# A change to a kernel

A Trainium2 kernel in raw Bass. Each change is traced through the code before it is run; then its result is given, and at the end why.

## The inputs

From the reference program:

~~~python
kernel_name = 'mk_hybrid_d2_jaxref_r8_120c12'
~~~

The reference program's inputs, by name, type and shape:

~~~text
L0_attn_a_x: float32 [16, 256, 128]
L0_attn_a_conv1_w: float32 [512, 1, 5]
L0_attn_a_conv1_b: float32 [512]
L0_attn_a_conv2_w: float32 [128, 4, 5]
L0_attn_a_conv2_b: float32 [128]
L0_attn_a_ln0_g: float32 [128]
L0_attn_a_ln0_b: float32 [128]
L0_attn_a_Wq: float32 [4, 128, 128]
L0_attn_a_bq: float32 [4, 128]
L0_attn_a_Wk: float32 [4, 128, 128]
L0_attn_a_bk: float32 [4, 128]
L0_attn_a_Wv: float32 [4, 128, 128]
L0_attn_a_bv: float32 [4, 128]
L0_attn_a_lnA_g: float32 [4, 128]
L0_attn_a_lnA_b: float32 [4, 128]
L0_attn_a_W1: float32 [128, 512]
L0_attn_a_b1: float32 [512]
L0_attn_a_W2: float32 [512, 128]
L0_attn_a_b2: float32 [128]
L0_attn_a_ln2_g: float32 [128]
L0_attn_a_ln2_b: float32 [128]
L0_attn_b_w_qkv: float32 [384, 128]
L0_attn_b_w_proj: float32 [128, 128]
L0_ffn_router_w: float32 [8, 128]
L0_ffn_router_b: float32 [8]
L0_ffn_expert_w: float32 [8, 128, 128]
L0_ffn_expert_b: float32 [8, 128]
L1_attn_a_Wqkv: float32 [128, 384]
L1_attn_a_bqkv: float32 [384]
L1_attn_a_Wo: float32 [128, 128]
L1_attn_a_bo: float32 [128]
L1_attn_b_Wqkv: float32 [384, 128]
L1_attn_b_bqkv: float32 [384]
L1_attn_b_Wo: float32 [128, 128]
L1_attn_b_bo: float32 [128]
L1_attn_b_wq: float32 [8]
L1_attn_b_wk: float32 [8]
L1_ffn_gamma: float32 [128]
L1_ffn_beta: float32 [128]
L1_ffn_Wr: float32 [128, 8]
L1_ffn_br: float32 [8]
L1_ffn_W1: float32 [8, 128, 512]
L1_ffn_b1: float32 [8, 512]
L1_ffn_W2: float32 [8, 512, 128]
L1_ffn_b2: float32 [8, 128]
~~~

## The kernel

This version passes the check below. Parts that the changes do not touch are left out, as marked.

~~~python
from collections import namedtuple
from contextlib import ExitStack
import numpy as np
import concourse.bass as bass
from concourse import mybir
F32 = mybir.dt.float32
BF16 = mybir.dt.bfloat16
U32 = mybir.dt.uint32
I32 = mybir.dt.int32
ALU = mybir.AluOpType
ACT = mybir.ActivationFunctionType
AX = mybir.AxisListType
P = 128
B = 16
N = 256
NT = N // P
C = 128
NH = 16
HD = C // NH
RW = 32
# ... lines 21 to 23 left out
MULT = 4
FF = 512
FJ = FF // P
E = 8
# ... lines 28 to 31 left out
PARTS = 2
HALF = B * NT // PARTS
SLOTS = 2 * P
MOST = HALF * P // SLOTS
TILES = 2 * MOST + E - 1
GY = 6
ROWS = TILES * SLOTS
GR = 4
GROUPS = HALF // GR
def semaphores(nc, ctx, prefix, names):
    sems = {n: nc.alloc_semaphore(f"{prefix}_{n}") for n in names.split()}
    def clear():
# ... lines 44 to 47 left out
def finished(eng, sem, n):
    if isinstance(n, int) and n < 0:
        return
    eng.wait_ge(sem, n + 1)
# ... lines 52 to 56 left out
def turn(nc, out, in_, ident):
    return nc.tensor.matmul(out, lhsT=in_, rhs=ident, start=True, stop=True, is_transpose=True)
def spread(ap, n):
    return ap.unsqueeze(len(ap.shape)).broadcast_to([*ap.shape, n])
def column(t, l):
    return t[:, :].rearrange("p (l o) -> p l o", o=1)[:, l, :]
def conv_phase(nc, g):
    U = 2
# ... lines 65 to 68 left out
    GC = 16
    NG = C // GC
    SH = TAPS + 1
    KR = SH * GC + 1
    QG = P // RW
    SETS = NG // QG
    RING = 3
    with ExitStack() as ctx:
        s = semaphores(nc, ctx, "cv", "x_first x_rest w later zero w1 w2 stats1 mv1 ve1 nm1 rstd1 shift1 out1 rt rT kept im0 im1 im2 "
                                      "c1 gl cy ys yt stats2 mv2 ve2 rstd2 out2 unt h")
        def sb(name, shape, dt=F32):
            return ctx.enter_context(nc.sbuf_tensor("cv_" + name, shape, dt))
# ... lines 81 to 87 left out
        wr = sb("wr", [P, NG, RW])
# ... lines 89 to 98 left out
        ys = sb("ys", [P, SETS, U, M2])
# ... lines 100 to 103 left out
        HT, ident, PS = g["HT"], g["ident"], g["PS"]
        shelf = [nc.dram_tensor(f"turned{k}", (C, NT * SPAN), F32, kind="Internal").ap() for k in range(2)]
        kept = [t.rearrange("(g c) (t x) -> c g t x", c=GC, t=NT) for t in shelf]
# ... lines 107 to 120 left out
        def _(sp):
# ... lines 122 to 129 left out
            for i in range(steps):
# ... lines 131 to 137 left out
                for k in range(SH):
                    at, par = divmod(k, NT)
# ... lines 140 to 185 left out
        def _(v):
# ... lines 187 to 218 left out
                v.tensor_copy(ys[:, :, :, :].rearrange("p s u m -> p (s u m)"), bank_y).then_inc(s["ys"], 1)
            def stats2(i):
                v.wait_ge(s["yt"], i + 1)
                finished(v, s["mv2"], i - 1)
                for u in range(U):
                    for t in range(NT):
                        at = (u * NT + t) * C
# ... lines 226 to 259 left out
        def _(pe):
            pe.wait_ge(s["w"], first)
            def turn_r(i):
                pe.wait_ge(s["out1"], i + 1)
                finished(pe, s["rT"], i - 1)
                for t in range(NT):
                    for u in range(U):
                        at = (t * U + u) * M2
# ... lines 268 to 301 left out
            def turn_back(i):
                pe.wait_ge(s["out2"], i + 1)
                finished(pe, s["h"], i - 1)
                for u in range(U):
                    for t in range(NT):
                        at = (u * NT + t) * M2
# ... lines 308 to 324 left out
        def _(act):
            act.preload_act_table_set("gelu_and_others")
            act.wait_ge(s["x_first"], 16)
            def normed1(i):
# ... lines 329 to 332 left out
                for u in range(U):
                    for t in range(NT):
                        k = u * NT + t
                        last = act.activation(r1[:, i % 2, u, t, :], xp[:, i * U + u, t, :], ACT.Identity,
                                              bias=shift[:, k:k + 1], scale=rstd[:, 0, k:k + 1])
                last.then_inc(s["out1"], 1)
            def hidden(i, k):
                act.wait_ge(s["zero"], 8)
                act.wait_ge(s["c1"], SETS * i + k + 1)
# ... lines 342 to 344 left out
            def save(i):
                act.wait_ge(s["unt"], i + 1)
                act.activation(hv[:, i], bank_b.rearrange("c (u p m) -> c u p m", u=U, p=NT), ACT.Identity,
                               bias=g["ln0_b"][:, 0:1], scale=g["ln0_g"][:, 0:1]).then_inc(s["h"], 1)
# ... lines 349 to 357 left out
def linear_phase(nc, g):
    U = 4
    K = B * L
    with ExitStack() as ctx:
        s = semaphores(nc, ctx, "la", "zero pkv pq kv q k qs ks kcs ksum kmean km kvm kvbd kv2 kv2s den dens z qc qsn out yz y "
                                      "stats mv ve nm rstd shift un unt h blank late rows")
        def sb(name, shape, dt=F32):
            return ctx.enter_context(nc.sbuf_tensor("la_" + name, shape, dt))
# ... lines 366 to 391 left out
        HT, ident, PS = g["HT"], g["ident"], g["PS"]
# ... lines 393 to 397 left out
        def rows(i, stored):
# ... lines 399 to 404 left out
        def _(sp):
            xd = g["x_dram"].rearrange("b (h p) c -> p b h c", p=P)
            sp.dma_start(g["X"][:, :, :, :], xd).then_inc(s["late"], 16)
            for dst, src in g["late_loads"]:
                sp.dma_start(dst, src).then_inc(s["late"], 16)
            sp.wait_ge(s["blank"], 1)
            for u in range(PARTS):
# ... lines 412 to 419 stand in the diff
            pool.memset(eps[:, :], LN_EPS_A).then_inc(s["zero"], 1)
            pool.memset(minus[:, :], -1.0).then_inc(s["zero"], 1)
            pool.memset(ones[:, :], 1.0).then_inc(s["zero"], 1)
            pool.wait_ge(s["zero"], 4)
            pool.memset(blank[:, :], 0.0).then_inc(s["blank"], 1)
            def root(i):
# ... lines 426 to 445 left out
        def _(v):
            def stats(i):
# ... lines 448 to 451 left out
                last.then_inc(s["stats"], 1)
            def aggr(i):
                u = i % U
                v.wait_ge(s["stats"], i + 1)
# ... lines 456 to 458 left out
            def take_kv(i):
                u = i % U
                bias = g["bkv"][:, layer(i), :].unsqueeze(1).broadcast_to([P, NT, 2 * C])
                v.wait_ge(s["pkv"], i + 1)
                v.tensor_tensor(kv[:, u], A[u].rearrange("p (h c) -> p h c", h=NT), bias, ALU.add).then_inc(s["kv"], 1)
# ... lines 464 to 484 left out
            def scaled(i):
# ... lines 486 to 488 left out
                v.tensor_tensor(y[:, u].rearrange("p h (n d) -> p (h n) d", d=HD),
                                A[u][:, 0:N].rearrange("p (n d) -> p n d", d=HD),
                                spread(z[:, u, :], HD), ALU.mult).then_inc(s["yz"], 1)
# ... lines 492 to 641 left out
def ffn_phase(nc, g):
    U = 2
    steps = B // U
    with ExitStack() as ctx:
        s = semaphores(nc, ctx, "ff", "zero fixed tick atick h0 up gl down y yt stats mv vareps rstd un ug ub x")
        def sb(name, shape, dt=F32):
            return ctx.enter_context(nc.sbuf_tensor("ff_" + name, shape, dt))
# ... lines 649 to 658 left out
        X, HT, ident, PS = g["X"], g["HT"], g["ident"], g["PS"]
        hv = HT[:, :, :].rearrange("p (i u) n -> p i u n", u=U)
        xv = X[:, :, :, :].rearrange("p (i u) h c -> p i u h c", u=U)
        up = [PS[:, 4 * u:4 * u + 2, :].rearrange("p b (j n) -> p (b j) n", n=N) for u in range(U)]
# ... lines 663 to 698 left out
                    v.scalar_tensor_tensor(out=y[:, u, :], in0=D[u][:, 0:N], scalar=g["b2"][:, 0:1],
                                           in1=h[:, par, u, :], op0=ALU.add, op1=ALU.add).then_inc(s["y"], 1)
# ... lines 701 to 775 left out
def moe0_phase(nc, g, name):
    U = 2
    steps = B // U
    EB = E // 2
# ... lines 780 to 782 left out
    with ExitStack() as ctx:
        s = semaphores(nc, ctx, name, "zero tick stats mv vareps rstd nm shift r rt rT lg lgb mx d eq rank best hot sum ex w ws wst "
                                      "wsT bias bx acc all side ptick part added")
        def sb(nm, shape, dt=F32):
            return ctx.enter_context(nc.sbuf_tensor(name + nm, shape, dt))
# ... lines 788 to 799 left out
        mx = sb("mx", [P, U, NT])
# ... lines 801 to 804 left out
        side = sb("side", [P, 2, EB, U, NT, C])
        X, ident, PS = g["X"], g["ident"], g["PS"]
        xv = X[:, :, :, :].rearrange("p (i u) h c -> p i u h c", u=U)
        T = [PS[:, 4 * u, :] for u in range(U)]
        R = [PS[:, 4 * u + 1, :] for u in range(U)]
# ... lines 810 to 854 left out
        def _(v):
# ... lines 856 to 865 left out
            def prepare(i, par, add_last_bias=lambda: None, beside=lambda k: None):
# ... lines 867 to 882 left out
                bias = g["rb0"][:, :].unsqueeze(1).broadcast_to([P, NT, E])
# ... lines 884 to 888 left out
                v.tensor_reduce(mt, lt, AX.X, ALU.max).then_inc(s["mx"], 1)
# ... lines 890 to 899 left out
                v.tensor_reduce(mt, ht, AX.X, ALU.max).then_inc(s["best"], 1)
# ... lines 901 to 950 left out
        def _(pe):
# ... lines 952 to 972 left out
            def prepare_bias(i):
# ... lines 974 to 978 left out
                last.then_inc(s["bias"], 1)
# ... lines 980 to 1007 left out
        def _(act):
# ... lines 1009 to 1036 left out
            def weigh(i, par, h):
                for u in range(U):
                    act.wait_ge(s["all"], ((i * NT + h) * 2 + 1) * U + u + 1)
                    for e in range(EB):
                        act.activation(side[:, par, e, u, h, :], Y[u][:, 1, e * C:(e + 1) * C], ACT.Copy,
                                       scale=hot[:, par, u, h, EB + e:EB + e + 1]).then_inc(s["side"], 1)
            def step(i, par, ahead):
# ... lines 1044 to 1049 left out
                weigh(i, par, 1)
                if ahead:
                    prepare_wsT(i + 1)
# ... lines 1053 to 1059 stand in the diff
    G = 4
    S = NH // G
    RING = 8
    KEYED = 3 * HD
    ROWS = KEYED + (2 if keep_max else 0)
    HN = NH // 2
    PAIRS = NH // 2
    normed = norm_eps is not None
# ... lines 1068 to 1096 left out
    SEG = 3 if causal else NT
    seg_len = P if causal else N
    with ExitStack() as ctx:
        s = semaphores(nc, ctx, name, "zero consts stats mv vareps rstd r rt rT qkv0 qkv1 raw0 raw sq ss sse ln root nwa "
# ... lines 1101 to 1104 left out
        def sb(nm, shape, dt=F32):
            return ctx.enter_context(nc.sbuf_tensor(name + nm, shape, dt))
# ... lines 1107 to 1124 left out
        mx = sb("mx", [P, NH, SEG])
# ... lines 1126 to 1134 left out
        X, ident, PS = g["X"], g["ident"], g["PS"]
# ... lines 1136 to 1138 left out
        if keep_max:
            MB = PS[:, 3:5, :]
# ... lines 1141 to 1159 left out
        if table:
            @block.sync
            def _(sp):
                sp.dma_start(g["wtab"][:, :, 0:FF + FJ], g["wtab_in"]).then_inc(s["vtab"], 16)
# ... lines 1164 to 1323 left out
        def _(v):
# ... lines 1325 to 1368 left out
            def prepare_hi(b):
# ... lines 1370 to 1372 left out
                for w in range(2):
                    rows = parts[:, b % 2, :, w, :, 0:KEYED].rearrange("p t n (k d) -> p t n k d", d=HD)
# ... lines 1375 to 1385 left out
            def prepare_max(b, j):
                v.wait_ge(s["top"], b * PAIRS + j + 1)
                bank = MB if b else MB0[j % 2]
# ... lines 1389 to 1477 left out
                v.scalar_tensor_tensor(out=x, in0=g["gy"][:, t % GY, 0, :], scalar=g["s1"][:, 1, t:t + 1], in1=x,
                                       op0=ALU.mult, op1=ALU.add).then_inc(s["tcm1"], 1)
                v.wait_ge(s["tcm1"], t + 1)
                v.scalar_tensor_tensor(out=x, in0=g["gy"][:, t % GY, 1, :], scalar=g["s2"][:, 1, t:t + 1], in1=x,
                                       op0=ALU.mult, op1=ALU.add).then_inc(s["tcm"], 1)
# ... lines 1483 to 1558 left out
        def _(pe):
# ... lines 1560 to 1583 left out
            def prepare_top(b, j):
# ... lines 1585 to 1588 left out
                bank = MB if b else MB0[j % 2]
                for t in range(NT):
                    keys = (t + 1) * P if causal else N
                    for i in range(2):
                        h = 2 * j + i
                        rows = slice(lane(h), lane(h) + KEYED)
# ... lines 1595 to 1604 left out
            def scores(b, j):
# ... lines 1606 to 1611 left out
                for t in range(NT):
                    lo = t * P if causal else 0
                    at = N if t else 0
                    for h in (2 * j, 2 * j + 1):
                        rows = slice(lane(h), lane(h) + ROWS)
# ... lines 1617 to 1621 left out
            def products(b, gg):
# ... lines 1623 to 1633 left out
                for t in range(NT):
                    lo = t * P if causal else 0
                    at = N if t else 0
# ... lines 1637 to 1828 left out
        def _(act):
            act.preload_act_table_set("natural_log_exp_and_others")
            def prepare_rT(b):
                act.wait_ge(s["rt"], b + 1)
                finished(act, s["qkv1"], b - 1)
                act.activation(rT[:, :], M0[:, 0:N], ACT.Copy).then_inc(s["rT"], 1)
            def prepare_root(b):
# ... lines 1836 to 1839 left out
                act.activation(rn[:, :, :], ln[:, :, :], ACT.Exp, scale=-0.5).then_inc(s["root"], 1)
# ... lines 1841 to 1844 left out
            def take_minus(b, half):
                act.wait_ge(s[("turn0", "turn1")[half]], b + 1)
                act.activation(qM[:, half * G // 2:(half + 1) * G // 2, :].rearrange("p g n -> p (g n)"),
                               M0.bitcast(BF16)[:, 0:G // 2 * N], ACT.Copy).then_inc(s[("qh0", "qh1")[half]], 1)
            def exps(b, h):
                act.wait_ge(s["sc"], b * NH + h + EXPS)
# ... lines 1851 to 1857 left out
            def complete_oT(b, half):
# ... lines 1859 to 1861 left out
                act.activation(oT[:, half * G // 2:(half + 1) * G // 2, :].rearrange("p g n -> p (g n)"), OB,
                               ACT.Copy).then_inc(s[("oT0", "oT1")[half]], 1)
            def complete_yT(b):
                act.wait_ge(s["yt"], b + 1)
                finished(act, s["proj"], b - 1)
                act.activation(yT[:, :], M0[:, 0:N], ACT.Copy).then_inc(s["yT"], 1)
# ... lines 1868 to 1914 left out
                prepare_root(0)
                take_k(0)
                prepare_rT(1)
# ... lines 1918 to 1927 stand in the diff
    half = sb("half", [P, GR])
    plus = sb("plus", [P, GR])
    minus = sb("minus", [P, GR])
    eps = sb("eps", [P, GR])
# ... lines 1932 to 1937 left out
    rstd2 = sb("rstd2", [P, U, HALF])
    nm = sb("nm", [P, U, HALF])
    scale1 = sb("scale1", [P, U, HALF])
# ... lines 1941 to 1947 stand in the diff
    h1 = sb("h1", [P, HALF, E])
    h2 = sb("h2", [P, HALF, E])
    ws = sb("ws", [P, HALF, E])
    mx = sb("mx", [P, HALF])
    s1, s2, pos = g["s1"], g["s2"], g["pos"]
# ... lines 1953 to 1955 left out
    gt = sb("gt", [P, E, MOST])
# ... lines 1957 to 1959 left out
    base = sb("base", [P, E])
    t1 = sb("t1", [P, HALF, E])
    t2 = sb("t2", [P, HALF, E])
    pf = sb("pf", [P, 2, HALF])
# ... lines 1964 to 1970 stand in the diff
    ZEROED = 11
    def part(i):
        u, gi = divmod(i, GROUPS)
        return u, slice(gi * GR, (gi + 1) * GR)
    def clear(pool):
# ... lines 1976 to 1980 left out
        for t in (ab, ca, cb):
            pool.memset(t[:, 0:8, :], 0.0).then_inc(s["zero"], 1)
# ... lines 1983 to 1989 stand in the diff
            last = v.bn_stats(st[:, t // HALF, t % HALF, :], xg[:, t, :])
        last.then_inc(s["stats"], 1)
    def aggr(v, i):
        v.wait_ge(s["stats"], i + 1)
        for t in range(i * GR, (i + 1) * GR):
            last = v.bn_aggr(mv[:, t // HALF, t % HALF, :], st[:, t // HALF, t % HALF, :])
        last.then_inc(s["mv"], 1)
    def root(pool, i, step):
# ... lines 1998 to 2010 left out
        if step == 2:
# ... lines 2012 to 2020 left out
            pool.tensor_tensor(shift2[:, u, ts], nm[:, u, ts], scale2[:, u, ts], ALU.mult).then_inc(s["cols"], 1)
    def scaled(act, i, side):
        u, _ = part(i)
        act.wait_ge(s["v6"], i + 1)
# ... lines 2025 to 2031 stand in the diff
        u, _ = part(i)
        v.wait_ge(s["v5"], i + 1)
        v.wait_ge(s["n"], 2 * i + 2)
        for t in range(i % GROUPS * GR, i % GROUPS * GR + GR):
            x = xg[:, u * HALF + t, :]
            last = v.tensor_scalar(x, x, scale1[:, u, t:t + 1], shift1[:, u, t:t + 1], ALU.mult, ALU.add)
        last.then_inc(s["xr"], 1)
    def turn_rows(pe, i, bank):
# ... lines 2040 to 2046 stand in the diff
        finished(act, s["lgm"], i - 2)
        act.activation(nT[:, i % 2, :], bank, ACT.Identity, bias=g["beta"][:, 0:1],
                       scale=g["gamma"][:, 0:1]).then_inc(s["nT"], 1)
    def logits(pe, i, bank):
        pe.wait_ge(s["nT"], i + 1)
        finished(pe, s["lgb"], i - 1)
        for t in range(GR):
# ... lines 2054 to 2062 left out
    def choose(v, u, part):
        if part == 0:
            v.wait_ge(s["lgb"], GROUPS * (u + 1))
            finished(v, s["best2"], u - 1)
            v.tensor_reduce(mx[:, :], lg[:, :, :], AX.X, ALU.max).then_inc(s["mx"], 1)
            v.wait_ge(s["mx"], u + 1)
            v.tensor_tensor(lg[:, :, :], lg[:, :, :], spread(mx[:, :], E), ALU.subtract).then_inc(s["d"], 1)
        if part == 1:
            v.wait_ge(s["ex"], u + 1)
            v.tensor_reduce(mx[:, :], pr[:, :, :], AX.X, ALU.add).then_inc(s["sum"], 1)
            v.wait_ge(s["sum"], u + 1)
            v.reciprocal(mx[:, :], mx[:, :]).then_inc(s["rsum"], 1)
            v.wait_ge(s["rsum"], u + 1)
            v.tensor_tensor(pr[:, :, :], pr[:, :, :], spread(mx[:, :], E), ALU.mult).then_inc(s["p"], 1)
            v.wait_ge(s["p"], u + 1)
            v.tensor_reduce(s1[:, u, :], pr[:, :, :], AX.X, ALU.max).then_inc(s["q2"], 1)
        if part == 2:
            v.wait_ge(s["q2"], u + 1)
            finished(v, s["p1"], u - 1)
            v.tensor_tensor(h1[:, :, :], pr[:, :, :], spread(s1[:, u, :], E), ALU.is_equal).then_inc(s["eq"], 1)
# ... lines 2083 to 2091 stand in the diff
                                   op0=ALU.mult, op1=ALU.add).then_inc(s["rest"], 1)
            v.wait_ge(s["rest"], u + 1)
            v.tensor_reduce(s2[:, u, :], ws[:, :, :], AX.X, ALU.max).then_inc(s["mx2"], 1)
            v.wait_ge(s["mx2"], u + 1)
            finished(v, s["f2"], u - 1)
            v.tensor_tensor(h2[:, :, :], ws[:, :, :], spread(s2[:, u, :], E), ALU.is_equal).then_inc(s["eq2"], 1)
# ... lines 2098 to 2100 left out
            v.tensor_reduce(mx[:, :], h2[:, :, :], AX.X, ALU.max).then_inc(s["best2"], 1)
            v.wait_ge(s["best2"], u + 1)
            v.tensor_tensor(h2[:, :, :], h2[:, :, :], spread(mx[:, :], E), ALU.is_equal).then_inc(s["hot2"], 1)
            v.wait_ge(s["hot2"], u + 1)
            finished(v, s["rank"], u - 1)
            v.tensor_tensor(ab[:, 8:, :], h1[:, :, :], h2[:, :, :], ALU.add).then_inc(s["both"], 1)
# ... lines 2107 to 2120 left out
    def ranks(pe, u, M):
        pe.wait_ge(s["zero"], ZEROED)
        pe.wait_ge(s["consts"], 1)
# ... lines 2124 to 2131 left out
    def place(v, u, part, M):
        rank = M[:, 0:HALF * E].rearrange("p (t e) -> p t e", e=E)
        total = M[:, HALF * E:HALF * E + E]
        many = g["many"][:, :].unsqueeze(1).broadcast_to([P, E, MOST])
        number = g["number"][:, :].unsqueeze(2).broadcast_to([P, TILES, E])
        if part == 0:
            v.wait_ge(s["rank"], u + 1)
            v.tensor_tensor(gt[:, :, :], spread(total, MOST), many, ALU.is_gt).then_inc(s["gt"], 1)
            v.wait_ge(s["gt"], u + 1)
            finished(v, s["base"], u - 1)
            v.tensor_reduce(na[:, 8:], gt[:, :, :], AX.X, ALU.add).then_inc(s["many"], 1)
            v.wait_ge(s["many"], u + 1)
            v.tensor_tensor(nb[:, 8:], na[:, 8:], na[:, 7:7 + E], ALU.add).then_inc(s["e1"], 1)
            v.wait_ge(s["e1"], u + 1)
            v.tensor_tensor(nd[:, 8:], nb[:, 8:], nb[:, 6:6 + E], ALU.add).then_inc(s["e2"], 1)
            v.wait_ge(s["e2"], u + 1)
            finished(v, s["ge"], u - 1)
            v.tensor_tensor(nb[:, 8:], nd[:, 8:], nd[:, 4:4 + E], ALU.add).then_inc(s["end"], 1)
            v.wait_ge(s["end"], u + 1)
            v.tensor_scalar(base[:, :], nb[:, 7:7 + E], float(SLOTS), None, ALU.mult).then_inc(s["base"], 1)
            v.tensor_tensor(ge[:, :, :], number, nb[:, 8:].unsqueeze(1).broadcast_to([P, TILES, E]),
                            ALU.is_ge).then_inc(s["ge"], 1)
            v.wait_ge(s["base"], u + 1)
            v.tensor_tensor(t1[:, :, :], rank, base[:, :].unsqueeze(1).broadcast_to([P, HALF, E]),
                            ALU.add).then_inc(s["rb"], 1)
        if part == 1:
            v.wait_ge(s["ge"], u + 1)
            v.tensor_reduce(tef[:, :], ge[:, :, :], AX.X, ALU.add).then_inc(s["tef"], 1)
            v.wait_ge(s["rb"], u + 1)
            v.tensor_tensor(t2[:, :, :], t1[:, :, :], h2[:, :, :], ALU.mult).then_inc(s["f2"], 1)
            v.tensor_tensor(h1[:, :, :], t1[:, :, :], h1[:, :, :], ALU.mult).then_inc(s["f1"], 1)
            v.wait_ge(s["tef"], u + 1)
            v.tensor_scalar(te[:, u, :], tef[:, :], float(E - 1), None, ALU.min).then_inc(s["te"], 1)
            v.wait_ge(s["f2"], u + 1)
            v.tensor_reduce(pf[:, 1, :], t2[:, :, :], AX.X, ALU.add).then_inc(s["p2"], 1)
            v.wait_ge(s["f1"], u + 1)
            v.tensor_reduce(pf[:, 0, :], h1[:, :, :], AX.X, ALU.add).then_inc(s["p1"], 1)
            v.wait_ge(s["p2"], u + 1)
            v.wait_ge(s["p1"], u + 1)
            v.tensor_copy(pos[:, u], pf[:, :, :]).then_inc(s["pos"], 1)
    def scatter(pool, u, t, k):
# ... lines 2173 to 2181 stand in the diff
def sparse_phase(nc, g, name, route, out=None):
    U = PARTS
    T2 = SLOTS // P
# ... lines 2185 to 2208 stand in the diff
        UP = [[PS[:, 1 + 2 * k + j, :] for j in range(2)] for k in range(2)]
        DN = PS[:, 5, :]
        M, M2 = PS[:, 6, :], PS[:, 7, :]
        block = ctx.enter_context(nc.Block())
        def tile_of(u, t):
            return xg[:, u * HALF + t, :]
        @block.sync
        def _(sp):
            def load_rows(q):
                u, i = divmod(q, TILES)
# ... lines 2219 to 2225 stand in the diff
                    sp.wait_ge(o["te"], u + 1)
                e = sp.value_load(te[0:1, u, i:i + 1], min_val=0, max_val=E - 1)
                finished(sp, s["y"], q - RING)
                sp.dma_start(wr[:, q % RING, :], g["wtab"][bass.ds(e, 1), :, :].rearrange("o p w -> p (o w)"))\
                  .then_inc(s[f"w{q % RING}"], 16)
# ... lines 2231 to 2236 stand in the diff
            load_rows(RING)
            load_rows(RING + 1)
# ... lines 2239 to 2276 stand in the diff
                v.wait_ge(s["up1"], q + 1)
                finished(v, s["down"], q - 2)
                for j in range(HJ, FJ):
                    last = v.tensor_scalar(hid[:, q % 2, j, :], UP[q % 2][1][:, (j - HJ) * SLOTS:(j - HJ + 1) * SLOTS],
                                           wr[:, q % RING, FF + j:FF + j + 1], 0.0, ALU.add, ALU.max)
                last.then_inc(s["rv"], 1)
# ... lines 2283 to 2300 stand in the diff
                if 12 <= q < 12 + GROUPS:
                    route.residual(v, GROUPS + q - 12)
                if 1 <= q <= GROUPS:
                    route.biased(v, GROUPS + q - 1, M2)
# ... lines 2305 to 2309 left out
                if q == 7:
                    route.choose(v, 1, 3)
                    route.count(v, 1)
# ... lines 2313 to 2320 stand in the diff
            relu(0)
# ... lines 2322 to 2341 stand in the diff
                u, i = divmod(q, TILES)
                if i == 0:
                    pe.wait_ge(o["te"], u + 1)
                expert[q] = pe.value_load(te[0:1, u, i:i + 1], min_val=0, max_val=E - 1)
                pe.wait_ge(s["xT"], q + 1)
                pe.wait_ge(s[f"w{q % RING}"], 16 * (q // RING + 1))
                for k in range(2):
                    finished(pe, s[("ra", "rv")[k]], q - 2)
                    for j in range(HJ):
                        at = (k * HJ + j) * P
# ... lines 2352 to 2354 left out
            def down(q):
# ... lines 2356 to 2364 left out
                last.then_inc(s["down"], 1)
# ... lines 2366 to 2383 left out
        def _(act):
# ... lines 2385 to 2390 left out
            def relu(q):
                act.wait_ge(s["up0"], q + 1)
                finished(act, s["down"], q - 2)
                for j in range(HJ):
                    last = act.activation(hid[:, q % 2, j, :], UP[q % 2][0][:, j * SLOTS:(j + 1) * SLOTS], ACT.Relu,
                                          bias=wr[:, q % RING, FF + j:FF + j + 1])
# ... lines 2397 to 2416 left out
def build(nc, d, out):
    with ExitStack() as ctx:
        def sb(name, shape, dt=F32):
            return ctx.enter_context(nc.sbuf_tensor(name, shape, dt))
        g = {"x_dram": d["x"]}
        g["X"] = sb("X", [P, B, NT, C])
        g["HT"] = sb("HT", [P, B, N])
        g["PS"] = ctx.enter_context(nc.psum_tensor("PS", [P, 8, 512], F32))
# ... lines 2425 to 2429 left out
        for n in CONV:
            g[n] = d[n]
# ... lines 2432 to 2437 stand in the diff
            full = g[name][tuple(slice(None) for _ in shape)]
            g[when].append((full, d[name]))
        const("ident", [P, P], "first_loads")
        for n in ("ln0_g", "ln0_b"):
            const(n, [P, 1], "first_loads")
        for n, shape in LATER.items():
            const(n, list(shape), "loads" if n in LINEAR else "late_loads")
# ... lines 2445 to 2450 left out
        g["s1"] = sb("s1", [P, PARTS, HALF])
        g["s2"] = sb("s2", [P, PARTS, HALF])
        g["pos"] = sb("pos", [P, PARTS, 2, HALF], U32)
        g["gy"] = sb("gy", [P, GY, 2, C])
        with ExitStack() as kept:
            route = routing(nc, kept, g, "m1a")
# ... lines 2457 to 2463 stand in the diff
LINEAR = ("Wq", "Wkv", "bq", "bkv", "lnA_g", "lnA_b", "head_mask", "pair_turn", "cosT", "sinT", "cosF", "sinF")
LATER = {
    "Wq": (P, L, C), "Wkv": (P, L, 2 * C), "bq": (P, L), "bkv": (P, L, 2 * C), "lnA_g": (P, L), "lnA_b": (P, L),
    "head_mask": (P, C), "pair_turn": (P, C), "cosT": (P, NT, C), "sinT": (P, NT, C), "cosF": (P, N), "sinF": (P, N),
    "W1": (P, FF), "b1": (P, FJ), "W2": (P, FJ, C), "b2": (P, 1), "ln2_g": (P, C), "ln2_b": (P, C),
    "rw0": (P, E), "rb0": (P, E), "ew0": (P, E, C), "eb0": (E, C), "first": (P, E),
    "a0_wqkv": (P, 3 * C), "a0_wo": (P, C),
    "a1_wqkv": (P, 3 * C), "a1_wo": (P, C), "a1_bqkv": (P, 3 * C), "a1_bo": (P, C), "tri": (P, NT, N),
# ... lines 2472 to 2478 stand in the diff
    t["ident"] = np.eye(P, dtype=np.float32)
    c = np.arange(C)
    t["head_mask"] = (c[:, None] // HD == c[None, :] // HD).astype(np.float32)
    m = np.zeros((C, C), np.float32)
    m[0::2, 1::2] = -np.eye(C // 2)
    m[1::2, 0::2] = np.eye(C // 2)
    t["pair_turn"] = m
    inv = np.float32(1.0) / np.float32(10000.0) ** (np.arange(0, C, 2, dtype=np.float32) / np.float32(C))
    freqs = np.repeat(np.arange(N, dtype=np.float32)[:, None] * inv[None, :].astype(np.float32), 2, axis=-1)
    cos, sin = np.cos(freqs).astype(np.float32), np.sin(freqs).astype(np.float32)
    t["cosF"], t["sinF"] = np.ascontiguousarray(cos.T), np.ascontiguousarray(sin.T)
    sign = np.where(c % 2 == 0, -1.0, 1.0).astype(np.float32)
    t["cosT"] = np.ascontiguousarray(cos.reshape(NT, P, C).transpose(1, 0, 2))
    t["sinT"] = np.ascontiguousarray((sin * sign).reshape(NT, P, C).transpose(1, 0, 2))
    t["first"] = np.tile(np.arange(E, 0, -1, dtype=np.float32), (P, 1))
# ... lines 2494 to 2499 stand in the diff
def conv_weights(w1, b1, w2, b2):
    gc, sh = 16, TAPS + 1
    ng = C // gc
    w1 = w1.reshape(ng, gc, MULT, TAPS)
    v1 = np.zeros((sh, gc, ng, NT, MULT), np.float32)
# ... lines 2505 to 2511 left out
        for at in range(3):
# ... lines 2513 to 2521 left out
    bias = np.repeat(b1.reshape(ng, 1, gc, MULT).transpose(0, 1, 3, 2), NT, axis=1)
    return {"c1_v": v1.reshape(sh * gc, -1), "c1_m": np.tile(eye, (sh, 1)), "c1_b": bias.reshape(1, -1),
            "c2_v": v2.reshape(P, -1), "c2_m": np.tile(eye, (NT * MULT, 1)), "c2_r": res.reshape(sh * gc + 1, -1)}
def laid_out(i):
    a = {}
    def every(v):
        return np.tile(np.asarray(v).reshape(1, -1), (P, 1))
# ... lines 2529 to 2574 left out
~~~

## The check

Each version is built for the chip and then run in the instruction-level simulator with its race detector on. The run must end, and the outputs must be finite and agree with the reference within bounds. A version can fail by a data race, a semaphore race, a deadlock, NaN or inf, wrong values, a read of memory that it has not written, or a refusal by the build. The simulator fills memory that was never written with NaN and refuses most reads of bytes that still belong to an earlier tile. The race detector takes semaphore waits and drains, with what follows from them, as order. Queue order serves between TensorE's matmuls and transposes, except in the row-tile case below; on another engine it does not order a compute instruction's write after an earlier compute instruction's read, whatever the distance. It also counts as data races, when nothing orders them, two engines on one PSUM bank and 32-partition quadrant, reads included; two matmuls from different row tiles of one tiling mode into one bank and quadrant; and two Pool instructions in which different Q7 cores both read or both write the same 16 partitions, the cores being counted from each operand's start partition. A wait on an engine's compute instruction covers its earlier compute instructions. Most reads of SBUF or PSUM bytes last written under another tensor's name are refused, padding included.

## Change 1, to the kernel above

~~~diff
--- before.py
+++ after.py
@@ -412,8 +412,11 @@
                 rows = g["xs"][u].rearrange("(k p f) c -> k p (f c)", p=P, f=SLOTS // P)
                 for k in range(TILES):
                     sp.dma_start(rows[k], blank[:, :]).then_inc(s["rows"], 16)
+            marked = g["xs_back"].rearrange("(k r) c -> k r c", r=SLOTS)
+            for k in range(TILES):
+                sp.dma_start(marked[k], g["blank_rows"]).then_inc(s["rows"], 16)
             sp.wait_ge(s["late"], 16 * (len(g["late_loads"]) + 1))
-            sp.wait_ge(s["rows"], 16 * PARTS * TILES)
+            sp.wait_ge(s["rows"], 16 * (PARTS + 1) * TILES)
         @block.gpsimd
         def _(pool):
             pool.memset(half[:, :], -0.5).then_inc(s["zero"], 1)
@@ -1053,7 +1056,7 @@
                 if i + 2 < steps:
                     prepare_r(i + 2)
             rounds(prepare, step)
-Routing = namedtuple("Routing", "s s1 s2 pos te clear consts stats aggr root residual scaled turn_rows take_rows "
+Routing = namedtuple("Routing", "s s1 s2 pos te tef clear consts stats aggr root residual scaled turn_rows take_rows "
                                 "logits biased choose exps count ranks place scatter")
 def attention_phase(nc, g, name, scale=1.0, norm_eps=None, weights=False, bias=False, causal=False, keep_max=False,
                     deflate=False, route=None, tail=False, table=False):
@@ -1918,10 +1921,10 @@
             steps(step)
             complete_oT(B - 1, 1)
             complete_yT(B - 1)
-def routing(nc, ctx, g, name):
+def routing(nc, ctx, g, name, back=False):
     s = semaphores(nc, ctx, name + "r", "zero stats mv vareps rstd v1 v2 v3 rstd2 v4 v5 v6 cols n xr nt nT lgm lgb mx d ex sum rsum p q2 eq "
                                         "rank1 best hot1 rest mx2 eq2 rank2 best2 hot2 both c1 c2 c4 c8 rank gt many e1 "
-                                        "e2 end base rb f1 p1 f2 p2 pos ge tef te sc0 sc1 consts")
+                                        "e2 end base rb f1 p1 f2 p2 pos ge tef te sc0 sc1 consts ids")
     U = PARTS
     def sb(nm, shape, dt=F32):
         return ctx.enter_context(nc.sbuf_tensor(name + nm, shape, dt))
@@ -1941,7 +1944,7 @@
     shift1 = sb("shift1", [P, U, HALF])
     scale2 = sb("scale2", [P, U, HALF])
     shift2 = sb("shift2", [P, U, HALF])
-    n = sb("n", [P, U, HALF, C])
+    n = sb("n", [P, U, HALF, C + 2 * back])
     nT = sb("nT", [P, 2, GR * P])
     lg = sb("lg", [P, HALF, E])
     pr = sb("pr", [P, HALF, E])
@@ -1964,7 +1967,7 @@
     ge = sb("ge", [P, TILES, E])
     tef = sb("tef", [P, TILES])
     te = sb("te", [P, U, TILES], I32)
-    X, ident, xs = g["X"], g["ident"], g["xs"]
+    X, ident, xs = g["X"], g["ident"], [g["xs"][0], g["xs_back"] if back else g["xs"][1]]
     xg = X[:, :, :, :].rearrange("p b h c -> p (b h) c")
     first = g["first"][:, :].unsqueeze(1).broadcast_to([P, HALF, E])
     bias = g["rb1"][:, :].unsqueeze(1).broadcast_to([P, GR, E])
@@ -1983,7 +1986,11 @@
         for t in (na, nb, nd):
             pool.memset(t[:, 0:8], 0.0).then_inc(s["zero"], 1)
         pool.wait_ge(s["zero"], ZEROED)
+    def best1(u):
+        return n[:, u, :, C + 1] if back and u == 1 else mx[:, :]
     def consts(act):
+        if back:
+            act.activation(n[:, 1, :, C], g["ids"][:, :], ACT.Copy).then_inc(s["ids"], 1)
         act.activation(trinb[:, :], g["trin"][:, :], ACT.Copy).then_inc(s["consts"], 1)
     def stats(v, i):
         for t in range(i * GR, (i + 1) * GR):
@@ -2025,7 +2032,7 @@
         act.wait_ge(s["cols"], 2 * i + 2)
         for t in range(2 * side, 2 * side + 2):
             t += i % GROUPS * GR
-            last = act.activation(n[:, u, t, :], xg[:, u * HALF + t, :], ACT.Identity, bias=shift2[:, u, t:t + 1],
+            last = act.activation(n[:, u, t, 0:C], xg[:, u * HALF + t, :], ACT.Identity, bias=shift2[:, u, t:t + 1],
                                   scale=scale2[:, u, t:t + 1])
         last.then_inc(s["n"], 1)
     def residual(v, i):
@@ -2040,7 +2047,7 @@
         pe.wait_ge(s["n"], 2 * i + 2)
         finished(pe, s["nT"], i - 1)
         for t in range(GR):
-            last = turn(nc, bank[:, t * P:(t + 1) * P], n[:, i // GROUPS, i % GROUPS * GR + t, :], ident[:, :])
+            last = turn(nc, bank[:, t * P:(t + 1) * P], n[:, i // GROUPS, i % GROUPS * GR + t, 0:C], ident[:, :])
         last.then_inc(s["nt"], 1)
     def take_rows(act, i, bank):
         act.wait_ge(s["nt"], i + 1)
@@ -2083,9 +2090,9 @@
             v.wait_ge(s["eq"], u + 1)
             v.tensor_tensor(h1[:, :, :], h1[:, :, :], first, ALU.mult).then_inc(s["rank1"], 1)
             v.wait_ge(s["rank1"], u + 1)
-            v.tensor_reduce(mx[:, :], h1[:, :, :], AX.X, ALU.max).then_inc(s["best"], 1)
+            v.tensor_reduce(best1(u), h1[:, :, :], AX.X, ALU.max).then_inc(s["best"], 1)
             v.wait_ge(s["best"], u + 1)
-            v.tensor_tensor(h1[:, :, :], h1[:, :, :], spread(mx[:, :], E), ALU.is_equal).then_inc(s["hot1"], 1)
+            v.tensor_tensor(h1[:, :, :], h1[:, :, :], spread(best1(u), E), ALU.is_equal).then_inc(s["hot1"], 1)
         if part == 3:
             v.wait_ge(s["hot1"], u + 1)
             v.scalar_tensor_tensor(out=ws[:, :, :], in0=h1[:, :, :], scalar=-2.0, in1=pr[:, :, :],
@@ -2173,9 +2180,11 @@
         if t == 0 and k == 0:
             pool.wait_ge(s["pos"], u + 1)
             pool.wait_ge(s["n"], 2 * GROUPS * (u + 1))
+            if back and u == 1:
+                pool.wait_ge(s["ids"], 1)
         pool.indirect_dma_start(xs[u], bass.IndirectOffsetOnAxis(ap=pos[:, u, k, t:t + 1], axis=0),
-                                n[:, u, t, :], None).then_inc(s[f"sc{u}"], 16)
-    return Routing(s=s, s1=s1, s2=s2, pos=pos, te=te, clear=clear, consts=consts,
+                                n[:, u, t, 0:C + 2 * (back and u == 1)], None).then_inc(s[f"sc{u}"], 16)
+    return Routing(s=s, s1=s1, s2=s2, pos=pos, te=te, tef=tef, clear=clear, consts=consts,
                    stats=stats, aggr=aggr, root=root, residual=residual, scaled=scaled, turn_rows=turn_rows,
                    take_rows=take_rows, logits=logits, biased=biased, choose=choose, exps=exps, count=count, ranks=ranks,
                    place=place, scatter=scatter)
@@ -2185,24 +2194,43 @@
     Q = U * TILES
     RING = 4
     HJ = FJ // 2
+    back = out is not None
     COMBINE = TILES + 4
+    COLLECT = TILES + 2
+    SETS = HALF // GR
+    def returned(q):
+        return back and q >= TILES
+    def landed(eng, q):
+        if returned(q):
+            eng.wait_ge(s[f"b{(q - TILES) % RING}"], 32 * ((q - TILES) // RING + 1))
+        else:
+            eng.wait_ge(s[f"y{q % RING}"], 16 * (q // RING + 1))
     with ExitStack() as ctx:
         s = semaphores(nc, ctx, name, "w0 w1 w2 w3 x0 x1 x2 x3 xt xT up0 up1 ra rv "
-                                      "down y y0 y1 y2 y3 g0 g1 g2 g3 g4 g5 cm1 cm stored")
+                                      "down y y0 y1 y2 y3 g0 g1 g2 g3 g4 g5 cm1 cm stored"
+                                      + " b0 b1 b2 b3 side dst z0 z1 z2 z3 zm1 zm" * back)
         o = route.s
         def sb(nm, shape, dt=F32):
             return ctx.enter_context(nc.sbuf_tensor(name + nm, shape, dt))
         wr = sb("wr", [P, RING, WROW])
-        xin = sb("xin", [P, RING, T2, C])
+        xin = sb("xin", [P, RING, T2, C + 2 * back])
         xT = sb("xT", [P, 2, SLOTS])
         hid = sb("hid", [P, 2, FJ, SLOTS])
         yo = sb("yo", [P, RING, T2, C])
+        if back:
+            side = sb("side", [P, T2])
+            dst = sb("dst", [P, RING, T2], U32)
+            whole = wr[:, :, :].rearrange("p r w -> p (r w)")
+            held_rows = [hid[:, k].rearrange("p j n -> p (j n)") for k in range(2)] + [whole[:, k * GR * T2 * C:(k + 1) * GR * T2 * C]
+                                                                                  for k in range(2)]
+            zy = [t.rearrange("p (k t c) -> p k t c", k=2, t=GR) for t in held_rows]
+            zrows = g["z"][0:2 * HALF * P, :].rearrange("(k i t p) c -> k i p t c", k=2, t=GR, p=P)
         gy = g["gy"]
         X, ident, PS = g["X"], g["ident"], g["PS"]
         W2e = g["W2e"]
         s1, s2, pos, te = route.s1, route.s2, route.pos, route.te
         xg = X[:, :, :, :].rearrange("p b h c -> p (b h) c")
-        xs, ys = g["xs"], g["ys"]
+        xs, ys = [g["xs"][0], g["xs_back"] if back else g["xs"][1]], g["ys"]
         xt_rows = [rows.rearrange("(i h p) c -> p i h c", h=T2, p=P) for rows in xs]
         yt_rows = [rows.rearrange("(i h p) c -> p i h c", h=T2, p=P) for rows in ys]
         XT = PS[:, 0, :]
@@ -2219,7 +2247,9 @@
                 if i == 0:
                     sp.wait_ge(o[f"sc{u}"], 16 * 2 * HALF)
                 finished(sp, s["xt"], q - RING)
-                sp.dma_start(xin[:, q % RING], xt_rows[u][:, i]).then_inc(s[f"x{q % RING}"], 16)
+                if returned(q - RING):
+                    sp.wait_ge(s["dst"], q - RING - TILES + 1)
+                sp.dma_start(xin[:, q % RING, :, 0:xs[u].shape[1]], xt_rows[u][:, i]).then_inc(s[f"x{q % RING}"], 16)
             def load(q):
                 u, i = divmod(q, TILES)
                 if i == 0:
@@ -2231,6 +2261,14 @@
             def store(q):
                 sp.wait_ge(s["y"], q + 1)
                 sp.dma_start(yt_rows[q // TILES][:, q % TILES], yo[:, q % RING]).then_inc(s[f"y{q % RING}"], 16)
+            def load_back(i):
+                for k in range(2):
+                    sp.dma_start(zy[i][:, k], zrows[k, i]).then_inc(s[f"z{i}"], 16)
+            def store_out(u, i):
+                og = out.rearrange("(i s) (h p) c -> i p s h c", s=2, p=P)
+                sp.wait_ge(s[("cm", "zm")[u]], GR * (i + 1))
+                at = u * SETS + i
+                sp.dma_start(og[at], X[:, 2 * at:2 * at + 2]).then_inc(s["stored"], 16)
             for q in range(RING):
                 load(q)
                 load_rows(q)
@@ -2239,38 +2277,62 @@
             for q in range(RING, Q):
                 if q + 2 < Q:
                     load_rows(q + 2)
-                store(q - RING)
+                if not returned(q - RING):
+                    store(q - RING)
                 load(q)
-            for q in range(Q - RING, Q):
-                store(q)
-            if out is not None:
-                og = out.rearrange("(i s) (h p) c -> i p s h c", s=2, p=P)
-                for i in range(B // 2):
-                    sp.wait_ge(s["cm"], 4 * i + 4)
-                    sp.dma_start(og[i], X[:, 2 * i:2 * i + 2]).then_inc(s["stored"], 16)
+            if back:
+                sp.wait_ge(s["down"], Q)
+                sp.wait_ge(s["y"], Q)
+                for k in range(RING):
+                    landed(sp, Q - 1 - k)
+                for i in range(SETS):
+                    load_back(i)
+                store_out(0, 0)
+                store_out(0, 1)
+                for i in range(SETS):
+                    if i >= 2:
+                        store_out(0, i)
+                    store_out(1, i)
                 sp.wait_ge(s["stored"], B // 2 * 16)
-            for k in range(RING):
-                sp.wait_ge(s[f"y{k}"], 16 * ((Q - 1 - k) // RING + 1))
+            else:
+                for q in range(Q - RING, Q):
+                    store(q)
+                for k in range(RING):
+                    landed(sp, Q - 1 - k)
         @block.gpsimd
         def _(pool):
-            def gather(u):
-                for k in range(RING):
-                    pool.wait_ge(s[f"y{k}"], 16 * (((u + 1) * TILES - 1 - k) // RING + 1))
-                for t in range(HALF):
-                    finished(pool, s["cm"], u * HALF + t - GY)
-                    for k in range(2):
-                        pool.indirect_dma_start(gy[:, (u * HALF + t) % GY, k, :], None, ys[u],
-                                                bass.IndirectOffsetOnAxis(ap=pos[:, u, k, t:t + 1], axis=0))\
-                            .then_inc(s[f"g{(u * HALF + t) % GY}"], 16)
+            def gather(at):
+                t, k = divmod(at, 2)
+                if at == 0:
+                    for j in range(RING):
+                        landed(pool, TILES - 1 - j)
+                if k == 0:
+                    finished(pool, s["cm"], t - GY)
+                pool.indirect_dma_start(gy[:, t % GY, k, :], None, ys[0],
+                                        bass.IndirectOffsetOnAxis(ap=pos[:, 0, k, t:t + 1], axis=0))\
+                    .then_inc(s[f"g{t % GY}"], 16)
+            def send_back(q):
+                pool.wait_ge(s["y"], q + 1)
+                pool.wait_ge(s["dst"], q - TILES + 1)
+                for h in range(T2):
+                    pool.indirect_dma_start(g["z"], bass.IndirectOffsetOnAxis(ap=dst[:, q % RING, h:h + 1], axis=0),
+                                            yo[:, q % RING, h, :], None).then_inc(s[f"b{(q - TILES) % RING}"], 16)
             for i in range(GROUPS, 2 * GROUPS):
                 for step in range(3):
                     route.root(pool, i, step)
             for at in range(2 * HALF):
                 pool.wait_ge(s["down"], 8 + at // 3)
                 route.scatter(pool, 1, at // 2, at % 2)
-            gather(0)
-            if out is not None:
-                gather(1)
+            if back:
+                for q in range(TILES, Q):
+                    send_back(q)
+                    if q >= COLLECT:
+                        gather(q - COLLECT)
+                for at in range(Q - COLLECT, 2 * HALF):
+                    gather(at)
+            else:
+                for at in range(2 * HALF):
+                    gather(at)
         @block.vector
         def _(v):
             def relu(q):
@@ -2283,18 +2345,40 @@
             def take_out(q):
                 v.wait_ge(s["down"], q + 1)
                 if q >= RING:
-                    v.wait_ge(s[f"y{q % RING}"], 16 * (q // RING))
+                    landed(v, q - RING)
                 v.tensor_tensor(yo[:, q % RING], DN[:, 0:T2 * C].rearrange("p (h c) -> p h c", h=T2),
                                 wr[:, q % RING, FF + FJ:WROW].unsqueeze(1).broadcast_to([P, T2, C]), ALU.add).then_inc(s["y"], 1)
-            def combine(u, t):
-                x = tile_of(u, t)
-                v.wait_ge(o["xr"], GROUPS * (u + 1))
-                v.wait_ge(s[f"g{(u * HALF + t) % GY}"], 32 * ((u * HALF + t) // GY + 1))
-                v.scalar_tensor_tensor(out=x, in0=gy[:, (u * HALF + t) % GY, 0, :], scalar=s1[:, u, t:t + 1], in1=x,
+            def address(q):
+                at = q - TILES
+                v.wait_ge(s[f"x{q % RING}"], 16 * (q // RING + 1))
+                if returned(q - RING):
+                    landed(v, q - RING)
+                finished(v, s["dst"], at - 1)
+                v.tensor_scalar(side[:, :], xin[:, q % RING, :, C + 1], route.tef[:, at:at + 1], float(E),
+                                ALU.add, ALU.not_equal).then_inc(s["side"], 1)
+                v.wait_ge(s["side"], at + 1)
+                v.scalar_tensor_tensor(out=dst[:, q % RING, :], in0=side[:, :], scalar=float(HALF * P),
+                                       in1=xin[:, q % RING, :, C], op0=ALU.mult, op1=ALU.add).then_inc(s["dst"], 1)
+            def combine(t):
+                x = tile_of(0, t)
+                v.wait_ge(o["xr"], GROUPS)
+                v.wait_ge(s[f"g{t % GY}"], 32 * (t // GY + 1))
+                v.scalar_tensor_tensor(out=x, in0=gy[:, t % GY, 0, :], scalar=s1[:, 0, t:t + 1], in1=x,
                                        op0=ALU.mult, op1=ALU.add).then_inc(s["cm1"], 1)
-                v.wait_ge(s["cm1"], u * HALF + t + 1)
-                v.scalar_tensor_tensor(out=x, in0=gy[:, (u * HALF + t) % GY, 1, :], scalar=s2[:, u, t:t + 1], in1=x,
+                v.wait_ge(s["cm1"], t + 1)
+                v.scalar_tensor_tensor(out=x, in0=gy[:, t % GY, 1, :], scalar=s2[:, 0, t:t + 1], in1=x,
                                        op0=ALU.mult, op1=ALU.add).then_inc(s["cm"], 1)
+            def combine_back(i):
+                v.wait_ge(o["xr"], 2 * GROUPS)
+                v.wait_ge(s[f"z{i}"], 32)
+                for k, weight in enumerate((s1, s2)):
+                    if k:
+                        v.wait_ge(s["zm1"], GR * (i + 1))
+                    for j in range(GR):
+                        t = i * GR + j
+                        x = tile_of(1, t)
+                        v.scalar_tensor_tensor(out=x, in0=zy[i][:, k, j, :], scalar=weight[:, 1, t:t + 1], in1=x,
+                                               op0=ALU.mult, op1=ALU.add).then_inc(s[("zm1", "zm")[k]], 1)
             def aside(q):
                 if 1 <= q <= GROUPS:
                     route.residual(v, q - 1)
@@ -2313,8 +2397,10 @@
                 if q == 9:
                     route.place(v, 1, 0, M)
                     route.place(v, 1, 1, M)
-                if COMBINE <= q < COMBINE + HALF:
-                    combine(0, q - COMBINE)
+                if back and q >= COLLECT + 3 and (q - COLLECT - 3) % 2 == 0:
+                    combine((q - COLLECT - 3) // 2)
+                if not back and COMBINE <= q < COMBINE + HALF:
+                    combine(q - COMBINE)
             for i in range(GROUPS, 2 * GROUPS):
                 route.stats(v, i)
                 route.aggr(v, i)
@@ -2322,20 +2408,27 @@
             for q in range(Q):
                 if q + 1 < Q:
                     relu(q + 1)
+                if returned(q + 1) and q + 1 < Q:
+                    address(q + 1)
                 take_out(q)
                 aside(q)
-            for t in range(Q - COMBINE, HALF):
-                combine(0, t)
-            if out is not None:
-                for t in range(HALF):
-                    combine(1, t)
+            if back:
+                done = (Q - COLLECT - 2) // 2
+                for t in range(done, HALF - SETS):
+                    combine(t)
+                for i in range(SETS):
+                    combine_back(i)
+                    combine(HALF - SETS + i)
+            else:
+                for t in range(Q - COMBINE, HALF):
+                    combine(t)
         @block.tensor
         def _(pe):
             def turn_in(q):
                 pe.wait_ge(s[f"x{q % RING}"], 16 * (q // RING + 1))
                 finished(pe, s["xT"], q - 1)
                 for h in range(T2):
-                    last = turn(nc, XT[:, h * P:(h + 1) * P], xin[:, q % RING, h, :], ident[:, :])
+                    last = turn(nc, XT[:, h * P:(h + 1) * P], xin[:, q % RING, h, 0:C], ident[:, :])
                 last.then_inc(s["xt"], 1)
             expert = {}
             def up(q):
@@ -2432,6 +2525,9 @@
         g["wtab"] = nc.dram_tensor("expert_rows", (E, P, WROW), F32, kind="Internal").ap()
         g["wtab_in"] = d["wtab"]
         g["xs"] = [nc.dram_tensor(f"rows_in{u}", (ROWS, C), F32, kind="Internal").ap() for u in range(PARTS)]
+        g["xs_back"] = nc.dram_tensor("rows_marked", (ROWS, C + 2), F32, kind="Internal").ap()
+        g["blank_rows"] = d["blank_rows"]
+        g["z"] = nc.dram_tensor("rows_back", (2 * HALF * P + SLOTS, C), F32, kind="Internal").ap()
         g["ys"] = [nc.dram_tensor(f"rows_out{u}", (ROWS, C), F32, kind="Internal").ap() for u in range(PARTS)]
         def const(name, shape, when="loads"):
             g[name] = sb("k_" + name, shape)
@@ -2457,7 +2553,7 @@
             attention_phase(nc, g, "a1", scale=HD ** -0.5, bias=True, causal=True, keep_max=True, route=route)
             sparse_phase(nc, g, "m1a", route)
         with ExitStack() as kept:
-            route = routing(nc, kept, g, "m1b")
+            route = routing(nc, kept, g, "m1b", back=True)
             attention_phase(nc, g, "a2", norm_eps=1e-6, weights=True, bias=True, keep_max=True, route=route, tail=True)
             sparse_phase(nc, g, "m1b", route, out)
 CONV = ("c1_v", "c1_m", "c1_b", "c2_v", "c2_m", "c2_r")
@@ -2472,7 +2568,7 @@
     "a2_wqkv": (P, 3 * C), "a2_wo": (P, C), "a2_bqkv": (P, 3 * C), "a2_bo": (P, C), "a2_wn": (P, 2 * C),
     "gamma": (P, 1), "beta": (P, 1), "rw1": (P, E), "rb1": (P, E), "b1e": (P, E, FJ),
     "W2e": (P, E, FJ, C), "b2e": (E, C),
-    "trin": (P, P), "many": (P, MOST), "number": (P, TILES),
+    "ids": (P, HALF), "trin": (P, P), "many": (P, MOST), "number": (P, TILES),
 }
 def tables():
     t = {}
@@ -2494,6 +2590,10 @@
     q = np.arange(N).reshape(NT, P).transpose(1, 0)
     t["tri"] = np.where(np.arange(N)[None, None, :] <= q[:, :, None], 0.0, -3e38).astype(np.float32)
     t["trin"] = -(np.arange(P)[:, None] >= np.arange(P)[None, :]).astype(np.float32)
+    t["ids"] = (np.arange(HALF)[None, :] * P + np.arange(P)[:, None]).astype(np.float32)
+    t["blank_rows"] = np.zeros((SLOTS, C + 2), np.float32)
+    t["blank_rows"][:, C] = HALF * P + np.arange(SLOTS)
+    t["blank_rows"][:, C + 1] = -100.0
     t["many"] = np.tile(np.arange(MOST, dtype=np.float32) * SLOTS, (P, 1))
     t["number"] = np.tile(np.arange(TILES, dtype=np.float32), (P, 1))
     return t
~~~

### Trace

1. Hunks in order.
   - Linear phase: 23 extra DMAs `marked[k] <- blank_rows`; final `rows` wait is 16·3·23 = 1104.
   - `Routing`: gains `tef`, semaphore `ids`, flag `back`; `n` widens to C+2.
   - `best1(u)`: replaces `mx` in part 2 of `choose`; `consts` writes column C.
   - `scatter`: sends 130 columns for u=1 to `xs_back`.
   - Sparse phase: semaphores b0–b3, side, dst, z0–z3, zm1, zm; tensors `side`, `dst`; views `zy` over `hid` and `wr`.
   - Sync: conditional stores, `load_back`, `store_out`.
   - Pool: `send_back` with interleaved `gather`.
   - Vector: `address`, `combine`, `combine_back`.
   - Build: DRAM `rows_marked`, `blank_rows`, `rows_back` (4352 rows).

2. Constants: HALF 16, TILES 23, Q 46, RING 4, COLLECT 25, COMBINE 27, SETS 4. Sync waits on the sum of all `rows` increments, so `rows_marked` is filled before the later phases. It is scattered into once, so unfilled slots keep the markers. The SBUF growth (`n` 256 B, `xin` 64 B, `ids` 64 B, `side` and `dst` 40 B) is small; a total cannot be formed.

3. Is column C+1 of `n` valid at the scatter? `v.tensor_reduce(best1(u), ...)` writes it for u=1, and the Pool waits on `pos` at 2, a later Vector instruction. Column C comes from ScalarE, closed by `pool.wait_ge(s["ids"], 1)`. Columns 0:C are covered by `n` at 16. The u=0 width is 128, matching `xs[0]`. PE now turns only `0:C`.

4. Does the address arithmetic hold? `best1` is 8−e for the first choice, since `first` is 8..1. `tef[at]` is the tile's expert, so the sum differs from 8 exactly for second choices. Side 0 gives row id, side 1 gives 2048+id. A blank has −100, so side is 1 and the row is 2048+2048+j, between 4096 and 4351: inside the 4352 rows. Rows 0–4095 are each written once, two per token. Unclipped `tef` is needed only on real tiles, where it equals the expert. It is written on all partitions from `total`, which `base` also uses there.

5. `xin` reuse. `load_rows(27)` overwrites slot 3 of tile 23; it waits `xt` at 24 and `dst` at 27−4−23+1 = 1. The `side` read precedes the `dst` instruction on Vector, and address completion covers both. The first load, q=23, still waits `sc1` at 512. Its scatters need at most `down` 18, reachable because sync has loaded up to tile 20 when it blocks in trip 21.

6. `dst` and `side` reuse. `address(27)` waits `landed(v, 23)`: b0 at 32. `finished(v, s["dst"], at - 1)` orders the rewrite of `side` after its last read, and `side` at at+1 orders the read after the write. `yo` slots: `take_out(26)` waits y2 at 96, six stores (2,6,…,22); `take_out(27)` waits b0 at 32. Each tile makes two sends, 32 in all, and the send for q+4 waits for `y` past `landed(q)`, so two tiles never fill one b wait together.

7. Deadlock on Vector trip q? `relu(q+1)` needs sync through load(q+1), preceded by `load_rows(q+3)`, which needs `address(q-1)`; that ran in trip q−2. `address(q+1)` needs send q−3, whose `y` and `dst` came earlier. Pool step q makes gather at=q−25; for t it needs combine t−6, run in trip 16+2t while the Pool is at 25+2t. Gather 0 needs the store of 22, issued in sync trip 26 behind `load_rows(28)`, which needs dst 2, address(24), trip 23. `combine(t)` in trip 28+2t needs gathers from Pool steps 25+2t and 26+2t, which need `y` 27+2t, already made. No cycle.

8. Tail. In-loop combines run at q=28,30,…,44: t=0..8; `done` = 19//2 = 9. Then 9..11, then four pairs ending with 15. The Pool gathers 21..31 after its loop. `landed(sp, …)` for 45, 44, 43, 42 waits b2 192, b1 192, b0 192, b3 160, matching 6, 6, 6 and 5 tiles. All sends have then landed before `load_back`.

9. `load_back` overwrites `hid` (1024 elements per k) and `wr` (2048 elements; RING weight rows of FF+FJ+C = 644 give 2576, C being the width added in `take_out`). `down` at 46 covers PE reads of `hid` and weights, and transitively the relus; `y` at 46 covers Vector's last read of `wr`. The names stay the same. Each z semaphore gets 32 from two DMAs; `combine_back` waits 32. `zm1` at 4(i+1) orders the second addition. Stores: at=0..7, eight DMAs, `stored` 128. `store_out` waits for `cm` or `zm` at 4(i+1), covering exactly its four tiles.

10. The non-back path: `returned` is False, all stores and the u=0 gather and combine remain as waits on y; the last combines run from t=46−27=19, so none remain, as before.

11. Operands: `tensor_scalar` with a [P,1] scalar and an immediate was already used in relu; Vector inputs here all start at partition 0. `dst` is U32 written from fp32, values below 4352, exact. The indirect scatter stays on GpSimd. How `d` is filled with `ids` and `blank_rows` is in unprinted lines.

12. Do concurrent sends write the same z rows? Within one send, blanks have distinct j, so no index repeats. Across tiles they do: two blank tiles at the end, such as 44 and 45, both write 4096..4351. `send_back(45)` waits only for `y` 46, which through `take_out` orders tile 41, not 44. The Trainium skill's DMA page says same-queue DMAs are not ordered, so these are unordered writes to dustbin rows. No line reads rows 4096 and above (`g["z"][0:2 * HALF * P, :]`), so values are safe.

13. Would that count as a race? Existing scatters also fly 32 at a time into one tensor, so whole-tensor indirect targets are not flagged pairwise there; those rows are disjoint, however. Whether dynamic row addresses are compared cannot be read from the code. This stays the one open risk.

14. Weighing: every value path, wait count and slot reuse closes. The riskiest new access is `send_back`'s scatter; its useful rows are closed by the four `landed(sp, Q - 1 - k)` waits. The repeated dustbin rows would be a data race if indirect writes are compared row by row. The forecast leans to a pass, with that race as the main alternative.

Verdict before the run: it passes the check (chance of passing: 63 in 100).

### Result

The version failed with a data race.

~~~text
RaceCondition: Single-core race (core 0)
WRITE(rows_back) without proper synchronization with prior op WRITE(rows_back) that updates m1b_b0 to 32, but this WRITE only waited on m1b_b0 >= 0 since its last clear or decrement (32 increments before that are not counted). Both are SDMA packets (numbered per (queue, engine) ring, over the whole run, in the order their producers registered them): prior is packet #193 on SWDGE queue 0 (qPoolDynamic) engine 8; current is packet #195 on SWDGE queue 0 (qPoolDynamic) engine 8: same ring (engine 8), but no packet from #193 up to (not including) #195 carries DMB or WB, and a bit on the later packe [cut]
Prior Instruction I-32734 :  PL DMACopy out=[dt.float32@rows_back_set:[[128, 4352], [1, 128]]] in=[dt.float32@m1byo_set+896:[[1024, 128], [1, 128]], dt.uint32@m1bdst_set+7:[[8, 128], [1, 1]], R[Pool_last_index_32732]] queue=qPoolDynamic mode=Copy oob_is_err=True cce_op=AluOpType.bypass single_packet=False ant_dge_precooked=False  update:S[m1b_b0]+=16
Current Instruction I-32742 :  PL DMACopy out=[dt.float32@rows_back_set:[[128, 4352], [1, 128]]] in=[dt.float32@m1byo_set+128:[[1024, 128], [1, 128]], dt.uint32@m1bdst_set+1:[[8, 128], [1, 1]], R[Pool_last_index_32740]] queue=qPoolDynamic mode=Copy oob_is_err=True cce_op=AluOpType.bypass single_packet=False ant_dge_precooked=False  update:S[m1b_b1]+=16
~~~

## Trying a fix

Step 12 found it: dustbin rows repeat across tiles. Here the prior, `dst` slot 3 completing `m1b_b0` at 32, is tile 23; the current, slot 0 with `m1b_b1`, is tile 24. Both are likely partly blank in half 1. Each marker needs its own row. The message is cut.

~~~diff
--- before.py
+++ after.py
@@ -415,5 +415,5 @@
             marked = g["xs_back"].rearrange("(k r) c -> k r c", r=SLOTS)
             for k in range(TILES):
-                sp.dma_start(marked[k], g["blank_rows"]).then_inc(s["rows"], 16)
+                sp.dma_start(marked[k], g["blank_rows"][k * SLOTS:(k + 1) * SLOTS, :]).then_inc(s["rows"], 16)
             sp.wait_ge(s["late"], 16 * (len(g["late_loads"]) + 1))
             sp.wait_ge(s["rows"], 16 * (PARTS + 1) * TILES)
@@ -2528,5 +2528,5 @@
         g["xs_back"] = nc.dram_tensor("rows_marked", (ROWS, C + 2), F32, kind="Internal").ap()
         g["blank_rows"] = d["blank_rows"]
-        g["z"] = nc.dram_tensor("rows_back", (2 * HALF * P + SLOTS, C), F32, kind="Internal").ap()
+        g["z"] = nc.dram_tensor("rows_back", (2 * HALF * P + ROWS, C), F32, kind="Internal").ap()
         g["ys"] = [nc.dram_tensor(f"rows_out{u}", (ROWS, C), F32, kind="Internal").ap() for u in range(PARTS)]
         def const(name, shape, when="loads"):
@@ -2592,6 +2592,6 @@
     t["trin"] = -(np.arange(P)[:, None] >= np.arange(P)[None, :]).astype(np.float32)
     t["ids"] = (np.arange(HALF)[None, :] * P + np.arange(P)[:, None]).astype(np.float32)
-    t["blank_rows"] = np.zeros((SLOTS, C + 2), np.float32)
-    t["blank_rows"][:, C] = HALF * P + np.arange(SLOTS)
+    t["blank_rows"] = np.zeros((ROWS, C + 2), np.float32)
+    t["blank_rows"][:, C] = HALF * P + np.arange(ROWS)
     t["blank_rows"][:, C + 1] = -100.0
     t["many"] = np.tile(np.arange(MOST, dtype=np.float32) * SLOTS, (P, 1))
~~~

The 5888 slots now carry distinct blank rows 4096 to 9983, inside a `rows_back` of 9984 rows, and fp32 holds these numbers exactly. Real rows stay below 4096, so no two sends share a row. DMA counts and SBUF stay the same. The risks are the unprinted declaration of `d["blank_rows"]`, which likely takes its shape from the table, and a second fault that the race hid. A pass is likely. Chance of passing: 83 in 100.

The patched version passed the check.

The patched version passed the check; it was not run on a chip. The guess at the unprinted declaration of `d["blank_rows"]` held: the larger table builds. The patch cures the fault, since the discard rows are now distinct and no wait was added. One row for each marker is more than is needed: the `y` wait places `send_back(q)` after the sends up to tile q − 4, so blanks of tiles four or more apart do not need different rows. The patch gives up space: `blank_rows` grows from 256 to 5888 rows and `rows_back` from 4352 to 9984. No printed place shows the same slip.

## Why change 1 failed

The rule: two writes to one row need a wait or an explicit drain from which the earlier one's completion follows. Within one ring, a later packet's write is ordered only after an earlier packet's read, not after its write. The Trainium skill's DMA page likewise asks for a wait on the first DMA's semaphore. `send_back` waits only for `y` and `dst`, which order some earlier sends but not the one just before.

Before the change, `store` wrote each tile to its own rows of `ys`, so within one sparse phase no row met a second write.

Only the checker objects. `zrows` reads `g["z"][0:2 * HALF * P, :]`, so no read sees rows from 4096 up, and whichever write lands last changes no output.

The trace in hindsight. Step 12 found the repeated rows and the missing wait, but stopped at "values are safe". The check counts unordered writes whether or not anything reads them. Its example, "two blank tiles at the end, such as 44 and 45", is too narrow: partly filled tiles can collide as well, and the reported pair is 23 and 24. Its "waits only for `y` 46" leaves out the `dst` wait, which also reaches back only to tile 41. A count would have shown how often the rows repeat across tiles: 5888 slots less 4096 assignments leave 1792 blanks for 256 rows, so some row is written by at least seven of the 23 tiles.

Step 13 said that row comparison "cannot be read from the code", and step 14 leaned to a pass. The unordered scatters into `xs` pass, which excludes pairwise whole-tensor flagging. That leaves row comparison or no check of such writes. The message bears out the first: it pairs the two h = 1 sends, not the first send of tile 24, which the code issues between them. Its whole-tensor `out` pattern does not contradict this, since the patched version keeps that target and passes with distinct rows.

To carry over. When a change sends padding through an indirect scatter, count the padding slots against the distinct discard rows across all sends in flight. Unordered writes to one discard row are a data race to this checker even if nothing reads that row.
